# A change to a kernel

A Trainium2 kernel in Tile for eight cores. Each change is traced through the code before it is run; then its result is given, and at the end why.

## The inputs

From the reference program:

~~~python
kernel_name = 'mk_perceiver_d1_seqx_r4_191c13'
~~~

The reference program's inputs, by name, type and shape, before any split over the cores:

~~~text
x: bfloat16 [128, 32, 1024]
ctx_1024: bfloat16 [128, 257, 256]
mask_SxS2_ff0: bfloat16 [32, 257]
L0_attn_Lambda_ri: bfloat16 [64, 2]
L0_attn_p_ri: bfloat16 [64, 2]
L0_attn_q_ri: bfloat16 [64, 2]
L0_attn_Vc_ri: bfloat16 [64, 64, 2]
L0_attn_Ct_ri: bfloat16 [1, 64, 2]
L0_attn_Bp: bfloat16 [64, 1]
L0_attn_D: bfloat16 [1]
L0_attn_log_step: bfloat16 [1]
L0_ffn_A_w: bfloat16 [512, 1024]
L0_ffn_B_w: bfloat16 [1024, 512]
L0_ffn_Wq_w: bfloat16 [16, 1024]
L0_ffn_keys: bfloat16 [64, 16]
~~~

## The kernel

This version passes the check below. Parts that the changes do not touch are left out, as marked.

~~~python
import numpy as np
import ml_dtypes
import concourse.bass as bass
import concourse.tile as tile
from concourse import mybir
from concourse.kernels.custom_comms.operand import DstId, get_peer_info, remote_transfer
from concourse.libnrt import PhysicalAddress
A = mybir.AluOpType
F = mybir.ActivationFunctionType
AX = mybir.AxisListType
f32 = mybir.dt.float32
bf16 = mybir.dt.bfloat16
PSUM = bass.MemoryType.PSUM
NB = 16
NT = 4
EPS = 1e-5
def input_shard_spec():
    c = ("core_a", "core_b", "hbm")
    return {"x": (c, None, None), "ctx_1024": (c, None, None),
            "L0_ffn_A_w": (c, None), "L0_ffn_B_w": (c, None)}
def _consts():
    p = np.arange(128)
# ... lines 23 to 46 left out
def kernel(tc, ins, outs):
    nc = tc.nc
    V, S, T, G = nc.vector, nc.scalar, nc.tensor, nc.gpsimd
# ... lines 50 to 56 left out
    with ExitStack() as es:
        sb1 = es.enter_context(tc.tile_pool(name="sb1", bufs=1))
        sb2 = es.enter_context(tc.tile_pool(name="sb2", bufs=2))
        sb3 = es.enter_context(tc.tile_pool(name="sb3", bufs=3))
        pmm = es.enter_context(tc.tile_pool(name="pmm", bufs=1, space=PSUM))
        pff = es.enter_context(tc.tile_pool(name="pff", bufs=1, space=PSUM))
        p1 = es.enter_context(tc.tile_pool(name="p1", bufs=1, space=PSUM))
        dr = es.enter_context(tc.tile_pool(name="dr", bufs=1, space=bass.MemoryType.DRAM))
        banks = es.enter_context(ExitStack())
        psc = banks.enter_context(tc.tile_pool(name="psc", bufs=2, space=PSUM))
        pq4 = None
        every = sb1.tile([128, 7, NT, 1024], bf16, name="every")
        wall = sb1.tile([128, 8, 1024], bf16, name="wall")
        xf = x[:, :, :].flatten_outer_dims()
        xt = [sb1.tile([128, 1024], bf16, name=f"x{t}") for t in range(NT)]
        cn = []
        def load_ctx(t, parts, extra=None):
            c = sb1.tile([128, 4, 2, 256], bf16, name=f"ctx{t}", tag="cx", bufs=3)
            cn.append(c)
            n = 4 // parts
            for i in range(parts):
                nc.sync.dma_start(
                    out=c[:, i * n:(i + 1) * n].rearrange("p b c f -> p b (c f)"),
                    in_=ctx[t * 4 + i * n:t * 4 + (i + 1) * n, 0:256, :].rearrange("b (p c) f -> p b (c f)", c=2))
                if extra is not None and i == 0:
                    nc.sync.dma_start(out=extra[:], in_=mask[:, :].unsqueeze(0).broadcast_to([4, 32, 257]))
                    nc.sync.dma_start(out=ctl[:], in_=ctx[:, 256, :])
        prm_b = sb1.tile([64, 6], bf16, name="prm_b")
        lam_b = sb1.tile([64, 2], bf16, name="lam_b")
        vc_b = sb1.tile([64, 64, 2], bf16, name="vc_b")
        bp_b = sb1.tile([64, 64], bf16, name="bp_b")
        ls_b = sb1.tile([64, 1], bf16, name="ls_b")
        d_b = sb1.tile([1, 1], bf16, name="d_b")
        cb = sb1.tile([128, 536], bf16, name="cb")
        cf = sb1.tile([128, 640], f32, name="cf")
        ck = sb1.tile([128, 129], f32, name="ck")
        ar = sb1.tile([128, 2], f32, name="ar")
        arall = sb1.tile([128, 8, 2], f32, name="arall")
        warm = sb1.tile([1, 1], f32, name="warm")
        V.memset(warm[:], 0.0)
        v256 = sb1.tile([128, NT, 33], bf16, name="v256")
        V.memset(v256[:], 1.0)
        ctl = sb1.tile([NB, 256], bf16, name="ctl")
        nc.scalar.dma_start(out=xt[0][:, 512:1024], in_=xf[0:128, 512:1024])
        S.activation(warm[:], warm[:], F.Exp)
        nhalf = sb1.tile([128, 1], f32, name="nhalf")
        V.memset(nhalf[:], -0.5)
        mrep = sb1.tile([128, 257], bf16, name="mrep")
# ... lines 105 to 107 left out
        nc.scalar.dma_start(out=vc_b[:], in_=ins["L0_attn_Vc_ri"][:, :, :])
        nc.scalar.dma_start(out=bp_b[:], in_=ins["L0_attn_Bp"][:, :].rearrange("n o -> o n").broadcast_to([64, 64]))
        nc.scalar.dma_start(out=prm_b[:, 0:2], in_=ins["L0_attn_Ct_ri"][0, :, :])
        pid = nc.scalar.partition_id()
        nc.scalar.dma_start(out=ck[:], in_=ck_d[bass.ds(pid, 1), :, :].rearrange("a p f -> (a p) f"))
        nc.gpsimd.dma_start(out=prm_b[:, 2:4], in_=ins["L0_attn_q_ri"][:, :])
        nc.gpsimd.dma_start(out=prm_b[:, 4:6], in_=ins["L0_attn_p_ri"][:, :])
        nc.gpsimd.dma_start(out=lam_b[:], in_=ins["L0_attn_Lambda_ri"][:, :])
        nc.gpsimd.dma_start(out=ls_b[:], in_=ins["L0_attn_log_step"][:].unsqueeze(0).broadcast_to([64, 1]))
        for b, eng in enumerate((nc.sync, nc.scalar, nc.sync, nc.scalar)):
            eng.dma_start(out=v256[32 * b:32 * b + 8, :, 0:32],
                          in_=ctx[:, 256, :].rearrange("(t b) (g d) -> b g t d", b=4, d=32)[b])
        ident = cb[:, 0:128]
        onehot = cb[:, 128:384]
        flip = cb[:, 408:536]
        indk = cb[:, 384:400].rearrange("p (h c) -> p h c", h=2)
        indv = cb[:, 400:408]
        a_s = sb1.tile([80, 1024], bf16, name="a_s")
        b_s = sb1.tile([128, 512], bf16, name="b_s")
        ky = sb1.tile([64, 80], bf16, name="ky")
        nc.sync.dma_start(out=xt[1][:], in_=xf[128:256, :])
        load_ctx(1, 1)
        nc.sync.dma_start(out=cf[:], in_=cf_d[:, :])
        nc.sync.dma_start(out=d_b[:], in_=ins["L0_attn_D"][:].unsqueeze(0))
        nc.sync.dma_start(out=a_s[0:64], in_=ins["L0_ffn_A_w"][:, :])
        nc.sync.dma_start(out=a_s[64:80], in_=ins["L0_ffn_Wq_w"][:, :])
        nc.sync.dma_start(out=ky[:, 64:80], in_=ins["L0_ffn_keys"][:, :])
        nc.sync.dma_start(out=b_s[:], in_=ins["L0_ffn_B_w"][:, :])
        for t in range(2, NT):
            nc.sync.dma_start(out=xt[t][:], in_=xf[t * 128:(t + 1) * 128, :])
            load_ctx(t, 1)
        v33 = [sb1.tile([128, 4, 2, 8, 33], bf16, name=f"v33_{t}") for t in range(2)]
        for t in range(2):
            V.memset(v33[t][:, :, :, :, 32:33], 1.0)
        V.memset(ky[:, 0:64], 0.0)
        ones = sb1.tile([128, 128], bf16, name="ones")
        V.memset(ones[:], 1.0)
        mrows = [sb1.tile([128, 128], bf16, name=f"mrow{i}") for i in range(2)]
        for m in mrows:
            V.memset(m[:], 0.0)
        crow = sb1.tile([128, 1024], bf16, name="crow")
        V.memset(crow[:], 0.0)
        k256 = sb1.tile([128, 2, NB], bf16, name="k256")
        kd = sb1.tile([128, NB, 2, 8], bf16, name="kd")
        def tail_keys():
            ptl = p1.tile([128, 2, NB], bf16, name="ptl", tag="tr")
            for h in range(2):
                T.transpose(ptl[:, h], ctl[:, h * 128:(h + 1) * 128], ident[0:NB, 0:NB])
            V.tensor_copy(k256[:], ptl[:])
            V.tensor_tensor(kd[:], indk.unsqueeze(1).broadcast_to([128, NB, 2, 8]),
                            k256[:].rearrange("p h b -> p b h").unsqueeze(3).broadcast_to([128, NB, 2, 8]), A.mult)
        vd = sb1.tile([128, 2, 8, 33], bf16, name="vd")
        def tails_v(t):
            G.tensor_tensor(vd[:, t % 2], indv.unsqueeze(2).broadcast_to([128, 8, 33]),
                            v256[:, t, :].unsqueeze(1).broadcast_to([128, 8, 33]), A.mult)
        def rstd_of(mv, name, scale=1.0):
            ve = sb3.tile([128, 2], f32, name=name, tag="rstd")
            if scale == 1.0:
                V.tensor_scalar(ve[:, 0:1], mv[:, 1:2], EPS, None, A.add)
            else:
                V.tensor_scalar(ve[:, 0:1], mv[:, 1:2], EPS, scale, A.add, A.mult)
            G.tensor_tensor(ve[:, 1:2], ve[:, 0:1], nhalf[:], A.pow)
            return ve[:, 1:2]
        def stats(src, name):
            st = sb3.tile([128, 2, 6], f32, name=name + "s", tag="bst")
            for i in range(2):
                V.bn_stats(st[:, i], src[:, i * 512:(i + 1) * 512])
            mv = sb3.tile([128, 2], f32, name=name + "m", tag="bmv")
            V.bn_aggr(mv[:], st[:])
            return mv
        rcs = sb1.tile([128, 16, 8], f32, name="rcs")
        xp, qT, et, kT, ex, an, x1T = {}, {}, {}, {}, {}, {}, {}
        qs = {}
        def q_stats(t):
            if t == 0:
                mv = stats(xt[t], f"q{t}")
                rs = rstd_of(mv, f"qr{t}", 32.0)
            xp[t] = sb2.tile([128, 2, 4, 4, 32], bf16, name="xp", bufs=3)
            for h in range(2):
                (V if t == 0 else G).tensor_copy(xp[t][:, h], xt[t][:, h * 512:(h + 1) * 512].rearrange("p (g r d) -> p r g d", g=4, r=4))
            if t:
                mv = stats(xt[t], f"q{t}")
                rs = rstd_of(mv, f"qr{t}", 32.0)
            qs[t] = (mv, rs)
        def q_norm(t):
            mv, rs = qs[t]
            qn = sb2.tile([128, 1024], bf16, name="qn", bufs=1)
            V.tensor_scalar(qn[:], xp[t][:].rearrange("p h r g d -> p (h r g d)"), mv[:, 0:1], rs, A.subtract, A.mult)
            qs[t] = qn
        def q_trans(t):
            pq = p1.tile([128, 2, 4, 128], bf16, name="pq", tag="tr")
            qv = qs[t][:].rearrange("p (h r k) -> p h r k", h=2, r=4)
            for h in range(2):
                for r in range(4):
                    T.transpose(pq[:, h, r], qv[:, h, r], ident)
            qT[t] = sb2.tile([128, 2, 4, 128], bf16, name="qT")
            V.tensor_copy(qT[t][:], pq[:])
        def q_tail(t, safe=False):
            pe = p1.tile([128, 128], f32, name="pe", tag="tr")
            T.matmul(pe[:], lhsT=mrep[0:32, 256:257].broadcast_to([32, 128]), rhs=onehot[0:32, 0:128], start=True,
                     stop=False, skip_group_check=True)
            for h in range(2):
                for bi in range(4):
                    T.matmul(pe[32 * bi:32 * bi + 8, :].rearrange("p (r s) -> p r s", r=4), lhsT=kd[:, 4 * t + bi, h, :],
                             rhs=qT[t][:, h, :, bi * 32:bi * 32 + 32], start=False, stop=(h == 1 and not safe),
                             skip_group_check=True)
            if safe:
                for bi in range(4):
                    T.matmul(pe[32 * bi:32 * bi + 8, :], lhsT=ident[0:8, 0:8], rhs=nmT[4 * t + bi][0:8, :], start=False,
                             stop=True, skip_group_check=True)
            et[t] = sb2.tile([128, 128], bf16, name="et")
            S.activation(et[t][:], pe[:], F.Exp)
        def keys(i):
            t, bi = divmod(i, 4)
            pk = p1.tile([128, 2, 256], bf16, name="pk", tag="tr")
            for h in range(2):
                for c in range(2):
                    T.transpose(pk[:, h, c * 128:(c + 1) * 128], cn[t][:, bi, c, h * 128:(h + 1) * 128], ident)
            kT[i] = sb2.tile([128, 2, 256], bf16, name="kT", bufs=3)
            V.tensor_copy(kT[i][:], pk[:])
        def vals(i):
            t, bi = divmod(i, 4)
            G.tensor_copy(v33[t % 2][:, bi, :, :, 0:32], cn[t][:, bi].rearrange("p c (g d) -> p c g d", d=32))
        pss = {}
        def scores(i, safe=False):
            t, bi = divmod(i, 4)
            ps = [psc.tile([128, 2, 2, 2, 128], f32, name="ps") for _ in range(2)]
            for c in range(2):
                for g in range(4):
                    lo = 32 * g
                    T.matmul(ps[g // 2][:, g % 2, :, c, :], lhsT=mrep[lo:lo + 32, c:256:2],
                             rhs=onehot[lo:lo + 32, :].rearrange("p (h k) -> p h k", h=2),
                             start=(c == 0), stop=False, skip_group_check=True)
            for c in range(2):
                for h in range(2):
                    for g in range(4):
                        lo = 32 * g
                        T.matmul(ps[g // 2][:, g % 2, h, c, :].rearrange("p (r s) -> p r s", r=4),
                                 lhsT=kT[i][lo:lo + 32, h, c * 128:(c + 1) * 128],
                                 rhs=qT[t][lo:lo + 32, h, :, bi * 32:bi * 32 + 32],
                                 start=False, stop=(c == 1 and h == 1 and not safe), skip_group_check=True)
            if safe:
                for c in range(2):
                    for h in range(2):
                        for g in range(4):
                            T.matmul(ps[g // 2][:, g % 2, h, c, :], lhsT=select[:, 4 * h + g, :], rhs=nmT[i][:],
                                     start=False, stop=(c == 1 and h == 1), skip_group_check=True)
            pss[i] = ps
        def expo(i, gp):
            e = sb3.tile([128, 2, 2, 2, 128], bf16, name="e", bufs=4)
            S.activation(e[:], pss[i][gp][:], F.Exp)
            ex[i, gp] = e
        nmT = {}
        select = None
        def max_setup():
            nonlocal select
            select = sb1.tile([128, 8, 128], bf16, name="select", tag="s4a")
            V.tensor_copy(select[:], ident[:, 0:8].unsqueeze(2).broadcast_to([128, 8, 128]))
        def maxes(i):
            t, bi = divmod(i, 4)
            qb = sb1.tile([128, 2, 4, 32], bf16, name="qb", tag="s4b")
            V.tensor_copy(qb[:], qT[t][:, :, :, bi * 32:bi * 32 + 32])
            m8 = sb1.tile([128, 8], f32, name="m8", tag="s4c")
            for h in range(2):
                for g in range(4):
                    lo = 32 * g
                    pm = p1.tile([128, 257], f32, name="pmax", tag="pv")
                    for c in range(2):
                        T.matmul(pm[:, c * 128:(c + 1) * 128], lhsT=onehot[lo:lo + 32, 0:128],
                                 rhs=mrep[lo:lo + 32, c:256:2], start=(c == 0), stop=False, skip_group_check=True)
                    T.matmul(pm[:, 256:257], lhsT=onehot[lo:lo + 32, 0:128], rhs=mrep[lo:lo + 32, 256:257],
                             start=False, stop=False, skip_group_check=True)
                    lq = qb[lo:lo + 32, h].rearrange("p r s -> p (r s)")
                    T.matmul(pm[:, 0:256], lhsT=lq, rhs=kT[i][lo:lo + 32, h, :], start=False, stop=False,
                             skip_group_check=True)
                    T.matmul(pm[:, 256:257], lhsT=lq, rhs=k256[lo:lo + 32, h, i:i + 1], start=False, stop=True,
                             skip_group_check=True)
                    V.tensor_reduce(m8[:, 4 * h + g:4 * h + g + 1], pm[:], AX.X, A.max)
            mb = sb1.tile([128, 8], bf16, name="m8b", tag="s4d")
            V.tensor_scalar(mb[:], m8[:], -1.0, None, A.mult)
            pt = p1.tile([8, 128], bf16, name="pmt", tag="tr")
            T.transpose(pt[:], mb[:], ident)
            nmT[i] = sb1.tile([128, 128], bf16, name=f"nmT{bi}", tag=f"nmT{bi}")
            V.memset(nmT[i][:], 0.0)
            V.tensor_copy(nmT[i][0:8, :], pt[:])
        pvs = {}
        def values(i, gp):
            t, bi = divmod(i, 4)
            if gp == 0:
                pv = pvs[i] = p1.tile([128, 8, 33], f32, name="pv", tag="pv")
                T.matmul(pv[:], lhsT=et[t][32 * bi:32 * bi + 8, :],
                         rhs=vd[32 * bi:32 * bi + 8, t % 2], start=True, stop=False, skip_group_check=True)
            pv = pvs[i]
            for g2 in range(2):
                for h in range(2):
                    g = h * 4 + gp * 2 + g2
                    for c in range(2):
                        T.matmul(pv[:, g, :], lhsT=ex[i, gp][:, g2, h, c, :], rhs=v33[t % 2][:, bi, c, g, :],
                                 start=False, stop=(gp == 1 and g2 == 1 and h == 1 and c == 1),
                                 skip_group_check=True)
            if gp == 0:
                return
            rc = rcs[:, i]
            V.reciprocal(rc, pv[:, :, 32])
            an[i] = sb1.tile([128, 8, 32], bf16, name=f"an{bi}", tag=f"an{bi}", bufs=2)
            V.tensor_tensor(an[i][:], pv[:, :, 0:32], rc.unsqueeze(2).broadcast_to([128, 8, 32]), A.mult)
        toep = sb1.tile([128, 1024], bf16, name="toep")
        def s4_gen():
# ... lines 316 to 318 left out
            eye2 = sb1.tile([64, 128], f32, name="eye2", tag="s4d")
            G.tensor_copy(eye2[:].rearrange("p (c j) -> p c j", c=2),
                          ident[0:64, 0:64].unsqueeze(1).broadcast_to([64, 2, 64]))
            w = sb1.tile([64, 128], f32, name="s4w")
# ... lines 323 to 325 left out
            X = sb1.tile([64, 2, 2], f32, name="s4X")
            Y = sb1.tile([64, 2, 2], f32, name="s4Y")
            V.tensor_reduce(Y[:, 0, :], w[:].rearrange("p (c j) -> p c j", c=2), AX.X, A.add)
            G.tensor_copy(X[:], prm_b[:, 0:4].rearrange("p (a c) -> p a c", a=2))
            G.tensor_copy(Y[:, 1, :], prm_b[:, 4:6])
            prm = sb1.tile([64, 20], f32, name="prm")
            t1 = sb1.tile([64, 2, 2, 2], f32, name="s4t1")
            t2 = sb1.tile([64, 2, 2, 2], f32, name="s4t2")
# ... lines 334 to 337 left out
            vm = prm[:, 0:16].rearrange("p (m a b c) -> p m a b c", m=2, a=2, b=2)
            G.tensor_tensor(vm[:, 0, :, :, 0], t1[:, :, :, 0], t2[:, :, :, 1], A.add)
            G.tensor_tensor(vm[:, 0, :, :, 1], t1[:, :, :, 1], t2[:, :, :, 0], A.subtract)
            G.tensor_copy(vm[:, 1, :, :, 0], vm[:, 0, :, :, 1])
# ... lines 342 to 344 left out
            ex = sb1.tile([64, 1], f32, name="s4ex")
            S.activation(ex[:], ls_b[:], F.Exp, scale=-1.0)
            G.tensor_scalar(prm[:, 18:19], ex[:], 2.0, None, A.mult)
            yield
            kpad = dr.tile([1, 1536], bf16, name="kpad")
            nc.sync.dma_start(out=kpad[:, 0:512], in_=crow[1:2, 0:512])
            pp = pmm.tile([128, 19], f32, name="pp", tag="mm")
            T.matmul(pp[:], lhsT=eye2[:], rhs=prm[:, 0:19], start=True, stop=True)
            pm = sb1.tile([128, 19], f32, name="pm")
            V.tensor_copy(pm[:], pp[:])
            a = sb1.tile([128, 64], f32, name="s4a")
            b = sb1.tile([128, 64], f32, name="s4b")
            c = sb1.tile([128, 64], f32, name="s4c")
            d = sb1.tile([128, 64], f32, name="s4d")
# ... lines 359 to 362 left out
            V.tensor_tensor(c[:], b[:], b[:], A.mult)
            V.tensor_tensor(d[:], d[:], c[:], A.add)
            V.reciprocal(c[:], d[:])
            V.tensor_tensor(a[:], a[:], c[:], A.mult)
            V.tensor_tensor(b[:], b[:], c[:], A.mult)
            yield
            pt = pmm.tile([128, 8], f32, name="pt", tag="mm")
            for ab, part in ((a, slice(0, 8)), (b, slice(8, 16))):
                for h in range(2):
                    lo = 64 * h
                    T.matmul(pt[lo:lo + 64, :], lhsT=ab[lo:lo + 64, :], rhs=pm[lo:lo + 64, part],
                             start=(ab is a), stop=(ab is b), skip_group_check=True)
            ts = sb1.tile([128, 8], f32, name="s4ts")
            z = sb1.tile([128, 14], f32, name="s4z")
            V.tensor_copy(ts[:], pt[:])
            V.memset(z[:, 13:14], -1.0)
            D, N, M, Q, W = (z[:, 2 * j:2 * j + 2] for j in range(5))
            G.tensor_scalar(D, ts[:, 6:8], cosc, None, A.mult)
            G.tensor_scalar(Q, ts[:, 2:4], ts[:, 4:5], None, A.mult)
            G.tensor_scalar(D[:, 0:1], D[:, 0:1], 1.0, None, A.add)
            G.tensor_scalar(W, ts[:, 2:4], ts[:, 5:6], None, A.mult)
            G.tensor_tensor(M, D, D, A.mult)
            G.tensor_tensor(N[:, 0:1], W[:, 1:2], Q[:, 0:1], A.subtract)
            G.tensor_tensor(z[:, 10:11], M[:, 0:1], M[:, 1:2], A.add)
            G.tensor_tensor(N[:, 1:2], W[:, 0:1], Q[:, 1:2], A.add)
            G.tensor_tensor(z[:, 11:12], z[:, 10:11], z[:, 13:14], A.pow)
            G.tensor_scalar(Q, N, D[:, 0:1], None, A.mult)
            G.tensor_scalar(W, N, D[:, 1:2], None, A.mult)
            G.tensor_tensor(z[:, 12:13], z[:, 11:12], cosc, A.mult)
            G.tensor_tensor(M[:, 0:1], W[:, 1:2], Q[:, 0:1], A.subtract)
            G.tensor_tensor(M[:, 1:2], W[:, 0:1], Q[:, 1:2], A.add)
            G.tensor_scalar(M, M, z[:, 12:13], None, A.mult)
            G.tensor_tensor(ar[:], M, ts[:, 0:2], A.subtract)
# ... lines 396 to 399 left out
            pb = sb1.tile([128, 16, 16], f32, name="s4pb")
            V.tensor_tensor(pb[:], ec, arall[:].rearrange("p a b -> p (a b)").unsqueeze(1).broadcast_to([128, 16, 16]),
                            A.mult)
            bs = sb1.tile([128, 16], f32, name="s4bs")
            V.tensor_reduce(bs[:], pb[:], AX.X, A.add)
            yield
            pkk = p1.tile([128, 8], f32, name="pkk", tag="tr")
            T.matmul(pkk[:], lhsT=dc, rhs=bs[:, 0:8], start=True, stop=False)
            T.matmul(pkk[:], lhsT=ds, rhs=bs[:, 8:16], start=False, stop=True)
            ks = sb1.tile([128, 8], f32, name="ks")
            V.tensor_copy(ks[:], pkk[:])
            V.tensor_tensor(ks[0:1, 0:1], ks[0:1, 0:1], d_b[:], A.add)
            kb = sb1.tile([128, 8], bf16, name="kb")
            V.tensor_copy(kb[:], ks[:])
            nc.sync.dma_start(out=kpad[0, 512:1536].rearrange("(p e) -> p e", e=8), in_=kb[:])
            base = kpad[:]
            hank = sb1.tile([128, 1024], bf16, name="hank", tag="s4d")
# ... lines 417 to 419 left out
            cs = sb1.tile([128, 4, 8], f32, name="cs")
            G.tensor_copy(cs[:, 0], kb[:])
            for j, st in enumerate((1, 2, 4)):
                G.tensor_copy(cs[:, j + 1, 0:st], cs[:, j, 0:st])
                G.tensor_tensor(cs[:, j + 1, st:8], cs[:, j, st:8], cs[:, j, 0:8 - st], A.add)
            yield
            pc = pff.tile([128, 1], f32, name="pc", tag="ff")
            T.matmul(pc[:], lhsT=tri, rhs=cs[:, 3, 7:8], start=True, stop=True)
            cr = sb1.tile([128, 1], f32, name="cr")
            S.copy(cr[:], pc[:])
            crb = sb1.tile([128, 8], bf16, name="crb")
            G.tensor_scalar(crb[:], cs[:, 3], cr[:], None, A.add)
            nc.sync.dma_start(out=crow[0:1, :].rearrange("a (p e) -> a p e", e=8), in_=crb[:])
            for h in range(2):
                ph = (p1 if h else pmm).tile([128, 512], f32, name="ph", tag="tr" if h else "mm")
                T.matmul(ph[:], lhsT=flip, rhs=hank[:, h * 512:(h + 1) * 512], start=True, stop=True)
                (V.tensor_copy if h else S.copy)(toep[:, h * 512:(h + 1) * 512], ph[:])
        def conv(po, lhs, h, last=True, part=None):
            n = 0 if part != 1 else 1
            for hh in range(h + 1) if part is None else (part,):
                for r in range(4):
                    off = 512 * (h - hh) - 32 * r
                    if off >= 0:
                        o, w = po[:, :], toep[:, off:off + 512]
                    else:
                        o, w = po[:, -off:512], toep[:, 0:512 + off]
                    T.matmul(o, lhsT=lhs(hh, r), rhs=w, start=(n == 0), stop=(last and hh == h and r == 3),
                             skip_group_check=True)
                    n += 1
        mine = sb1.tile([128, 1024], bf16, name="mine")
        wT = sb1.tile([128, 8, 64], bf16, name="wT")
        def a_rhs(m):
            return wall[:, :, m * 64:(m + 1) * 64]
        def b_rhs(n, h):
            return wall[:, 4 * h:4 * h + 4, 512 + n * 128:512 + (n + 1) * 128]
        def weights_gen():
            am = sb1.tile([80, 1], f32, name="am")
            S.activation(mine[0:80], a_s[:], F.Copy, scale=-1.0 / 1024, accum_out=am[:])
            yield
            V.tensor_scalar(a_s[:], a_s[:], am[:], None, A.add)
            yield
            pw = pff.tile([128, 9, 64], bf16, name="pwa", tag="ff")
            T.transpose(pw[0:80, 8], ky[:], ident[0:64, 0:64])
            for m in range(8):
                T.transpose(pw[:, m], a_s[0:64, m * 128:(m + 1) * 128], ident[0:64, 0:64])
            V.tensor_copy(mine[:, 0:512], pw[:, 0:8].rearrange("p j n -> p (j n)"))
            kyT = sb1.tile([80, 64], bf16, name="kyT")
            V.tensor_copy(kyT[64:80], pw[64:80, 8])
            yield
            pw = pff.tile([128, 4, 128], bf16, name="pwb", tag="ff")
            for n in range(4):
                T.transpose(pw[:, n], b_s[:, n * 128:(n + 1) * 128], ident)
            V.tensor_scalar(mine[:, 512:1024], pw[:].rearrange("p j n -> p (j n)"), 2.0, None, A.mult)
            yield
            pw = pff.tile([128, 8, 64], f32, name="pwt", tag="ff")
            for m in range(8):
                T.matmul(pw[:, m], lhsT=a_s[64:80, m * 128:(m + 1) * 128], rhs=kyT[64:80, :], start=(m == 0),
                         stop=(m == 7), skip_group_check=True)
            V.tensor_copy(wT[:], pw[:])
            yield
            inc = cc.remote_dma_broadcast_einops(wall[:], mine[:], remote_sem=cc.sems[3 * NT + 5],
                                                 repeat="R p f -> S p R f")
            cc.wait_inc(cc.sems[3 * NT + 5], inc, acquire=[wall[:]])
        x2s, st2s = {}, {}
        pend, pend2, pend3, gated = [], [], [], []
        def rest1(t):
            x1 = sb2.tile([128, 2, 4, 128], bf16, name="x1T")
            xv = xp[t][:].rearrange("p h r g d -> p h r (g d)")
            for h in range(2):
                px = pmm.tile([128, 4, 128], f32, name="px", tag="mm")
                for r in range(4):
                    T.matmul(px[:, r, :], lhsT=xv[:, h, r], rhs=ident, start=(r == 0), stop=False,
                             skip_group_check=True)
                for bi in range(4):
                    T.matmul(px[:, :, bi * 32:bi * 32 + 32],
                             lhsT=an[4 * t + bi][:, h * 4:h * 4 + 4, :],
                             rhs=ident.rearrange("p (r s) -> p r s", r=4), start=False, stop=(bi == 3),
                             skip_group_check=True)
                S.copy(x1[:, h], px[:])
                yield
            x1s = sb2.tile([128, 1024], bf16, name="x1s", bufs=2)
            st = sb3.tile([128, 2, 6], f32, name="c_st", tag="bst")
            for h in range(2):
                pi = pmm.tile([128, 512], f32, name="pi", tag="mm")
                pv_ = pi[:].rearrange("p (g r d) -> p r g d", g=4, r=4)
                for r in range(4):
                    T.matmul(pv_[:, r], lhsT=x1[:, h, r, :], rhs=ident.rearrange("p (g d) -> p g d", g=4),
                             start=(r == 0), stop=(r == 3), skip_group_check=True)
                S.copy(x1s[:, h * 512:(h + 1) * 512], pi[:])
                if h == 0:
                    V.bn_stats(st[:, h], x1s[:, h * 512:(h + 1) * 512])
                    yield
            mv = sb3.tile([128, 2], f32, name="c_mv", tag="bmv")
            mb = sb2.tile([128, 1], bf16, name="mb")
            rs = []
            def norm():
                V.bn_stats(st[:, 1], x1s[:, 512:1024])
                V.bn_aggr(mv[:], st[:])
                V.tensor_scalar(mb[:], mv[:, 0:1], -1.0, None, A.mult)
                rs.append(rstd_of(mv, f"cr{t}"))
            pend3.append(norm)
            yield
            while pend3:
                pend3.pop()()
            rs = rs[0]
            x2 = x2s[t] = sb2.tile([128, 1024], bf16, name="x2", bufs=2)
            st2 = sb3.tile([128, 2, 6], f32, name="f_st", tag="bst2", bufs=2)
            for h in range(2):
                p = pmm.tile([128, 512], f32, name="po", tag="mm")
                conv(p, lambda hh, r: x1[:, hh, r, :], h, last=False, part=0)
                if h == 0:
                    pend.append(lambda: mean_row(t, mb))
                yield
                while pend:
                    pend.pop()()
                if h == 1:
                    conv(p, lambda hh, r: x1[:, hh, r, :], h, last=False, part=1)
                T.matmul(p[:], lhsT=mrows[t % 2][:], rhs=crow[:, h * 512:(h + 1) * 512], start=False, stop=True,
                         skip_group_check=True)
                V.scalar_tensor_tensor(x2[:, h * 512:(h + 1) * 512], p[:], rs, x1s[:, h * 512:(h + 1) * 512],
                                       A.mult, A.add)
                if h == 0:
                    V.bn_stats(st2[:, 0], x2[:, 0:512])
                    yield
            st2s[t] = st2
            pend.append(lambda: V.bn_stats(st2[:, 1], x2[:, 512:1024]))
        def rest1_last(t):
            x1 = sb2.tile([128, 2, 4, 128], bf16, name="x1T")
            xv = xp[t][:].rearrange("p h r g d -> p h r (g d)")
            for h in range(2):
                px = pq4.tile([128, 4, 128], f32, name="pxl", tag="qb" if h else "qa")
                for r in range(4):
                    T.matmul(px[:, r, :], lhsT=xv[:, h, r], rhs=ident, start=(r == 0), stop=False,
                             skip_group_check=True)
                for bi in range(4):
                    T.matmul(px[:, :, bi * 32:bi * 32 + 32],
                             lhsT=an[4 * t + bi][:, h * 4:h * 4 + 4, :],
                             rhs=ident.rearrange("p (r s) -> p r s", r=4), start=False, stop=(bi == 3),
                             skip_group_check=True)
                (V.tensor_copy if h else S.copy)(x1[:, h], px[:])
            yield
            x1s = sb2.tile([128, 1024], bf16, name="x1s", bufs=2)
            st = sb3.tile([128, 2, 6], f32, name="c_st", tag="bst")
            pis = []
            for h in range(2):
                pi = pq4.tile([128, 512], f32, name="pil", tag="qd" if h else "qc")
                pis.append(pi)
                pv_ = pi[:].rearrange("p (g r d) -> p r g d", g=4, r=4)
                for r in range(4):
                    T.matmul(pv_[:, r], lhsT=x1[:, h, r, :], rhs=ident.rearrange("p (g d) -> p g d", g=4),
                             start=(r == 0), stop=(r == 3), skip_group_check=True)
                S.copy(x1s[:, h * 512:(h + 1) * 512], pi[:])
            for h in range(2):
                V.bn_stats(st[:, h], pis[h][:])
            mv = sb3.tile([128, 2], f32, name="c_mv", tag="bmv")
            V.bn_aggr(mv[:], st[:])
            mb = sb2.tile([128, 1], bf16, name="mb")
            V.tensor_scalar(mb[:], mv[:, 0:1], -1.0, None, A.mult)
            rs = rstd_of(mv, f"cr{t}")
            yield
            po = [pq4.tile([128, 512], f32, name="pol", tag=q) for q in ("qa", "qb")]
            conv(po[0][:], lambda hh, r: x1[:, hh, r, :], 0, last=False, part=0)
            yield
            conv(po[1][:], lambda hh, r: x1[:, hh, r, :], 1, last=False, part=0)
            yield
            mean_row(t, mb, S.copy)
            conv(po[1][:], lambda hh, r: x1[:, hh, r, :], 1, last=False, part=1)
            yield
            x2 = x2s[t] = sb2.tile([128, 1024], bf16, name="x2", bufs=2)
            for h in range(2):
                T.matmul(po[h][:], lhsT=mrows[t % 2][:], rhs=crow[:, h * 512:(h + 1) * 512], start=False, stop=True,
                         skip_group_check=True)
            for h in range(2):
                V.scalar_tensor_tensor(x2[:, h * 512:(h + 1) * 512], po[h][:], rs, x1s[:, h * 512:(h + 1) * 512],
                                       A.mult, A.add)
        def rest2_end(t, send, bank):
            x2 = x2s[t]
            half = [slice(0, 512), slice(512, 1024)]
            u2T = sb2.tile([128, 8, 128], bf16, name="u2T", bufs=2)
            st2 = st2s.get(t)
            for h in range(2):
                pu = bank["pu"][h]([128, 4, 128], bf16, name="pul")
                for m in range(4):
                    T.transpose(pu[:, m], x2[:, (4 * h + m) * 128:(4 * h + m + 1) * 128], ident)
                if h == 0 and st2 is None:
                    st2 = sb3.tile([128, 2, 6], f32, name="f_st", tag="bst2", bufs=2)
                    for k in range(2):
                        V.bn_stats(st2[:, k], x2[:, half[k]])
                (V.tensor_copy if t == NT - 1 else S.copy)(u2T[:, 4 * h:4 * h + 4], pu[:])
            yield
# ... lines 610 to 612 left out
            s0 = sb2.tile([128, 64], f32, name="s0")
            S.copy(s0[:], psr[:])
            mv2 = sb3.tile([128, 2], f32, name="f_mv", tag="bmv2", bufs=2)
            V.bn_aggr(mv2[:], st2[:])
            rs2 = rstd_of(mv2, f"fr{t}")
            yield
            gt, scale = gate(s0, rs2)
            yield
            pz = bank["pz"]([128, 512], f32, name="pzl")
# ... lines 622 to 624 left out
            zg = sb2.tile([128, 64, 8], bf16, name="zg")
            zf = zg[:].rearrange("p e k -> p (e k)")
            zT = sb2.tile([128, 4, 128], bf16, name="zT")
            pzv = pz[:].rearrange("p (e k) -> p e k", k=8)
            for q in range(2):
                e = slice(32 * q, 32 * q + 32)
                V.scalar_tensor_tensor(zg[:, e], pzv[:, e], scale,
                                       gt[:, e].unsqueeze(2).broadcast_to([128, 32, 8]), A.mult, A.mult)
            yield
            pf = [bank["pf"][h]([128, 512], f32, name="pfl") for h in range(2)]
            own = [h for h in range(2) if h or t < NT - 1]
            for h in own:
                T.matmul(pf[h][:], lhsT=ident, rhs=x2[:, half[h]], start=True, stop=False, skip_group_check=True)
            for q in range(2):
                pzt = bank["pzt"][q]([128, 2, 128], bf16, name="pztl")
# ... lines 640 to 643 left out
            o = sb2.tile([128, 1024], bf16, name="o")
            for q in range(2):
                for h in range(2):
                    for n in range(2 * q, 2 * q + 2):
                        T.matmul(pf[h][:].rearrange("p (r e) -> p r e", r=4), lhsT=zT[:, n], rhs=b_rhs(n, h), start=(n == 0 and h not in own),
                                 stop=(n == 3), skip_group_check=True)
            for h in range(2):
                if h in own:
                    S.copy(o[:, half[h]], pf[h][:])
                else:
                    V.tensor_tensor(o[:, half[h]], pf[h][:], x2[:, half[h]], A.add)
                if t == NT - 1:
                    send(t, o, h, NT - 1 + h)
            if t < NT - 1:
                send(t, o, slice(0, 2), t)
        def mean_row(t, mb, copy=V.tensor_copy):
            pm_ = p1.tile([1, 128], f32, name="pmean", tag="tr")
            T.matmul(pm_[:], lhsT=mb[:], rhs=ident, start=True, stop=True)
            copy(mrows[t % 2][0:1, :], pm_[:])
        def gate(s0, rs2):
            gt, scale = gate2(*gate_exp(*gate1(s0, rs2)))
            return gt, scale
        def gate1(s0, rs2):
            r8 = sb2.tile([128, 16], f32, name="r8")
            s1 = sb2.tile([128, 64], f32, name="s1")
            s2 = sb2.tile([128, 64], f32, name="s2")
            nm = sb2.tile([128, 4], f32, name="nm")
            V.max(r8[:, 0:8], s0[:])
            V.scalar_tensor_tensor(nm[:, 0:1], r8[:, 0:1], -1.0, rs2, A.mult, A.mult)
            V.match_replace(s1[:], r8[:, 0:8], s0[:], -3e38)
            V.max(r8[:, 8:16], s1[:])
            V.match_replace(s2[:], r8[:, 8:16], s1[:], -3e38)
            return s0, rs2, nm, s2
        def gate_exp(s0, rs2, nm, s2):
            eg = sb2.tile([128, 64], f32, name="eg")
            S.activation(eg[:], s0[:], F.Exp, bias=nm[:, 0:1], scale=rs2)
            return eg, nm, s2, rs2
        def gate2(eg, nm, s2, rs2):
            gt = sb2.tile([128, 64], f32, name="gt")
            V.scalar_tensor_tensor(gt[:], s2[:], -3e38, eg[:], A.is_le, A.mult, accum_out=nm[:, 1:2])
            V.reciprocal(nm[:, 2:3], nm[:, 1:2])
            V.tensor_tensor(nm[:, 3:4], nm[:, 2:3], rs2, A.mult)
            return gt, nm[:, 3:4]
        def rest2(t, send):
            x2 = x2s[t]
            while pend:
                pend.pop()()
            u2T = sb2.tile([128, 8, 128], bf16, name="u2T", bufs=2)
            pu = pff.tile([128, 8, 128], bf16, name="pu", tag="ff")
            for m in range(8):
                T.transpose(pu[:, m], x2[:, m * 128:(m + 1) * 128], ident)
            S.copy(u2T[:, 0:4], pu[:, 0:4])
            V.tensor_copy(u2T[:, 4:8], pu[:, 4:8])
            mv2 = sb3.tile([128, 2], f32, name="f_mv", tag="bmv2", bufs=2)
# ... lines 698 to 700 left out
            psr = pff.tile([128, 64], f32, name="psr", tag="ff")
            for m in range(8):
                T.matmul(psr[:], lhsT=u2T[:, m], rhs=wT[:, m], start=(m == 0), stop=(m == 7))
            s0 = sb2.tile([128, 64], f32, name="s0")
            V.tensor_copy(s0[:], psr[:])
            yield
            part = gate1(s0, rs2)
            pend2.append(lambda: gated.append(gate2(*gate_exp(*part))))
            pz = pff.tile([128, 512], f32, name="pz", tag="ff")
            for m in range(4):
                T.matmul(pz[:].rearrange("p (r e) -> p r e", r=8), lhsT=u2T[:, m], rhs=a_rhs(m), start=(m == 0), stop=False)
            yield
            while pend2:
                pend2.pop()()
            gt, scale = gated.pop()
            for m in range(4, 8):
                T.matmul(pz[:].rearrange("p (r e) -> p r e", r=8), lhsT=u2T[:, m], rhs=a_rhs(m), start=False, stop=(m == 7))
            zg = sb2.tile([128, 64, 8], bf16, name="zg")
            V.scalar_tensor_tensor(zg[:], pz[:].rearrange("p (e k) -> p e k", k=8), scale,
                                   gt[:].unsqueeze(2).broadcast_to([128, 64, 8]), A.mult, A.mult)
            yield
            zf = zg[:].rearrange("p e k -> p (e k)")
            pzt = pff.tile([128, 4, 128], bf16, name="pzt", tag="ff")
            for n in range(4):
                T.transpose(pzt[:, n], zf[:, n * 128:(n + 1) * 128], ident)
            zT = sb2.tile([128, 4, 128], bf16, name="zT")
            V.tensor_copy(zT[:], pzt[:])
            yield
            o = sb2.tile([128, 1024], bf16, name="o")
            for h in range(2):
                pf = pff.tile([128, 512], f32, name="pf", tag="ff")
                for n in range(4):
                    T.matmul(pf[:].rearrange("p (r e) -> p r e", r=4), lhsT=zT[:, n], rhs=b_rhs(n, h), start=(n == 0), stop=(n == 3))
                V.tensor_tensor(o[:, h * 512:(h + 1) * 512], pf[:], x2[:, h * 512:(h + 1) * 512], A.add)
                yield
            send(t, o, slice(0, 2), t)
        of = out[:, :, :].flatten_outer_dims().rearrange("(r t p) (h f) -> t p r h f", r=8, p=128, h=2)
        late = []
        total = []
        flags = sb1.tile([128, 8, 1], f32, name="flags")
        redo = nc.dram_tensor("redo", [8, 128, NT * 1024], bf16, kind="Internal")
# ... lines 742 to 745 left out
        with tc.collective(replica_groups=[list(range(8))], shared_outs=[every[:], flags[:], redo[:], wall[:], arall[:]], sems=3 * NT + 7) as cc, \
                tc.manual_schedule():
            def send(t, o, h, k):
                cols = slice(0, 1024) if isinstance(h, slice) else slice(h * 512, (h + 1) * 512)
                pat = of[t].rearrange("p r h f -> p r (h f)")[:, :, cols]
                if k == 0:
                    cc.wait_entry_barrier(synchronizes=[every[:]])
                for arm in tc.SwitchCoreId([mybir.EngineType.Pool], n=128):
                    rank = arm.logical % 8
                    base = arm.logical - rank
                    if rank:
                        peer = get_peer_info(arm.pa, phys[base])
                        cc.remote_dma_fused([remote_transfer(
                            dst_ids=[DstId(rid=phys[base].rid, pnc=phys[base].pnc)],
                            dma_engine_mask=peer.peer_dma_mask, remote_sem=cc.sems[3 * k + (rank > 2) + (rank > 5)].sem,
                            src=o[:, cols], dst=every[:, rank - 1, t, cols])])
                late.append((k, pat, o[:, cols], every[:, :, t, cols]))
            def store():
                while late:
                    k, pat, own, got = late.pop(0)
                    for arm in tc.SwitchCoreId([mybir.EngineType.Pool, mybir.EngineType.SP], n=128):
                        if arm.logical % 8 == 0:
                            nc.sync.dma_start(out=pat[:, 0], in_=own)
                            for far, (lo, hi) in enumerate(((1, 3), (3, 6), (6, 8))):
                                inc = sum(get_peer_info(phys[arm.logical + q], arm.pa).peer_dma_mask.bit_count()
                                          for q in range(lo, hi))
                                cc.wait_inc(cc.sems[3 * k + far], inc, acquire=[got[:, lo - 1:hi - 1]])
                                nc.sync.dma_start(out=pat[:, lo:hi], in_=got[:, lo - 1:hi - 1])
            def nxt(it):
                return next(it, None)
# ... lines 776 to 786 left out
            def s4_step(i, p):
                if (i, p) in s4_at:
                    nxt(s4)
            for i in range(17):
# ... lines 791 to 803 left out
                if live:
                    expo(i, 0)
                while pend2:
                    pend2.pop()()
                nxt(r1)
                if live:
# ... lines 810 to 812 left out
                nxt(r2)
                while pend3:
                    pend3.pop()()
                if bi == (2 if t else 1) and t + 1 < NT:
                    q_norm(t + 1)
# ... lines 818 to 830 left out
                if bi == 0:
# ... lines 832 to 835 left out
                    r2 = rest2(t - 2, send) if 2 <= t < NT else iter(())
                while pend:
                    pend.pop()()
                nxt(r2)
                if i in wts_at:
# ... lines 841 to 851 left out
            pq4 = banks.enter_context(tc.tile_pool(name="pq4", bufs=1, space=PSUM))
            def bank(pool, tag):
                return lambda shape, dtype, name: pool.tile(shape, dtype, name=name, tag=tag)
            mm, ff, tr, pvb = bank(pmm, "mm"), bank(pff, "ff"), bank(p1, "tr"), bank(p1, "pv")
            qa, qb, qc, qd = (bank(pq4, q) for q in ("qa", "qb", "qc", "qd"))
            ra = rest1_last(3)
            r2 = rest2_end(2, send, dict(pu=(ff, mm), psr=tr, pz=ff, pzt=(tr, tr), pf=(pvb, mm)))
            rl = rest2_end(3, send, dict(pu=(qc, qd), psr=tr, pz=qa, pzt=(qc, qd), pf=(qb, ff)))
            nxt(r2)
            c1 = sb1.tile([128, 128], f32, name="c1", tag="s4a")
            c2 = sb1.tile([128, 128], f32, name="c2", tag="s4b")
            bad = sb1.tile([128, 2], f32, name="bad")
            badb = sb1.tile([128, 1], bf16, name="badb")
            rf = rcs[:].rearrange("p i g -> p (i g)")
            V.tensor_scalar(c1[:], rf, 1e-15, None, A.is_ge)
            V.scalar_tensor_tensor(c2[:], rf, 1e15, c1[:], A.is_le, A.mult, accum_out=bad[:, 0:1])
            V.tensor_scalar(badb[:], bad[:, 0:1], -1.0, 128.0, A.mult, A.add)
            nxt(ra)
            nxt(r2)
            pb = p1.tile([128, 1], f32, name="pbad", tag="pv")
            T.matmul(pb[:], lhsT=ones[:], rhs=badb[:], start=True, stop=True)
            V.tensor_copy(bad[:, 1:2], pb[:])
            inc = cc.remote_dma_broadcast_einops(flags[:], bad[:, 1:2], remote_sem=cc.sems[3 * NT + 3],
# ... lines 875 to 888 left out
            fm = sb1.tile([128, 1], f32, name="fm")
            V.tensor_reduce(fm[:], flags[:].rearrange("p r f -> p (r f)"), AX.X, A.max)
            fi = sb1.tile([128, 1], mybir.dt.int32, name="fi")
# ... lines 892 to 901 left out
            psc = banks.enter_context(tc.tile_pool(name="psc2", bufs=2, space=PSUM))
            with tc.If(anybad > 0):
                max_setup()
                del cn[:]
                for t in range(NT):
# ... lines 907 to 925 left out
                    def resend(t, o, h, k):
                        return cc.remote_dma_broadcast_einops(
                            redo[:, :, t * 1024:(t + 1) * 1024], o[:], remote_sem=cc.sems[3 * NT + 4],
                            repeat="R p f -> S R p f")
                    o_t = []
                    for _ in rest2(t, lambda *a: o_t.append(a)):
                        pass
                    total.append(resend(*o_t[0]))
                cc.wait_inc(cc.sems[3 * NT + 4], sum(total), acquire=[redo[:, :, :]])
                for t in range(NT):
# ... lines 936 to 938 left out
~~~

## The check

Each version is built for the chip and then run in the instruction-level simulator with its race detector on. The run must end, and the outputs must be finite and agree with the reference within bounds. A version can fail by a data race, a semaphore race, a deadlock, NaN or inf, wrong values, a read of memory that it has not written, or a refusal by the build. The simulator fills memory that was never written with NaN and refuses most reads of bytes that still belong to an earlier tile. Tile gives a tile its slot at its first write; tiles of one tag take their slots in the order in which the code first writes them, while other ready work may be reordered; a deadlock over slots is found when the kernel is built.

## Change 1, to the kernel above

~~~diff
--- before.py
+++ after.py
@@ -146,6 +146,7 @@
         for m in mrows:
             V.memset(m[:], 0.0)
         crow = sb1.tile([128, 1024], bf16, name="crow")
+        ncr = sb1.tile([128, 1024], bf16, name="ncr")
         V.memset(crow[:], 0.0)
         k256 = sb1.tile([128, 2, NB], bf16, name="k256")
         kd = sb1.tile([128, NB, 2, 8], bf16, name="kd")
@@ -498,6 +499,7 @@
                 S.copy(x1[:, h], px[:])
                 yield
             x1s = sb2.tile([128, 1024], bf16, name="x1s", bufs=2)
+            x1m = sb1.tile([128, 1024], f32, name="x1m")
             st = sb3.tile([128, 2, 6], f32, name="c_st", tag="bst")
             for h in range(2):
                 pi = pmm.tile([128, 512], f32, name="pi", tag="mm")
@@ -510,13 +512,21 @@
                     V.bn_stats(st[:, h], x1s[:, h * 512:(h + 1) * 512])
                     yield
             mv = sb3.tile([128, 2], f32, name="c_mv", tag="bmv")
-            mb = sb2.tile([128, 1], bf16, name="mb")
+            ms = sb2.tile([128, 1], f32, name="ms")
             rs = []
+            if t == 0:
+                for h in range(2):
+                    pc = pmm.tile([128, 512], f32, name="pcr", tag="mm")
+                    T.matmul(pc[:], lhsT=ones[0:1, :], rhs=crow[0:1, h * 512:(h + 1) * 512], start=True, stop=True)
+                    S.activation(ncr[:, h * 512:(h + 1) * 512], pc[:], F.Copy, scale=-1.0)
             def norm():
                 V.bn_stats(st[:, 1], x1s[:, 512:1024])
                 V.bn_aggr(mv[:], st[:])
-                V.tensor_scalar(mb[:], mv[:, 0:1], -1.0, None, A.mult)
                 rs.append(rstd_of(mv, f"cr{t}"))
+                G.tensor_tensor(ms[:], mv[:, 0:1], rs[0], A.mult)
+                for h in range(2):
+                    c = slice(h * 512, (h + 1) * 512)
+                    G.scalar_tensor_tensor(x1m[:, c], ncr[:, c], ms[:], x1s[:, c], A.mult, A.add)
             pend3.append(norm)
             yield
             while pend3:
@@ -526,17 +536,11 @@
             st2 = sb3.tile([128, 2, 6], f32, name="f_st", tag="bst2", bufs=2)
             for h in range(2):
                 p = pmm.tile([128, 512], f32, name="po", tag="mm")
-                conv(p, lambda hh, r: x1[:, hh, r, :], h, last=False, part=0)
-                if h == 0:
-                    pend.append(lambda: mean_row(t, mb))
+                conv(p, lambda hh, r: x1[:, hh, r, :], h, last=(h == 0), part=0)
                 yield
-                while pend:
-                    pend.pop()()
                 if h == 1:
-                    conv(p, lambda hh, r: x1[:, hh, r, :], h, last=False, part=1)
-                T.matmul(p[:], lhsT=mrows[t % 2][:], rhs=crow[:, h * 512:(h + 1) * 512], start=False, stop=True,
-                         skip_group_check=True)
-                V.scalar_tensor_tensor(x2[:, h * 512:(h + 1) * 512], p[:], rs, x1s[:, h * 512:(h + 1) * 512],
+                    conv(p, lambda hh, r: x1[:, hh, r, :], h, part=1)
+                V.scalar_tensor_tensor(x2[:, h * 512:(h + 1) * 512], p[:], rs, x1m[:, h * 512:(h + 1) * 512],
                                        A.mult, A.add)
                 if h == 0:
                     V.bn_stats(st2[:, 0], x2[:, 0:512])
~~~

### Trace

1. The diff, hunk by hunk.
 - Hunk 1 adds `ncr`, [128, 1024] bf16 in `sb1`, 2048 B per partition, not memset.
 - Hunk 2 adds `x1m`, [128, 1024] f32 in `sb1`, 4096 B, bufs=1, taken once per `rest1` call.
 - Hunk 3 replaces bf16 `mb` by f32 `ms`. At `t == 0` it adds two matmuls into `pcr` (`pmm`, tag "mm") from `ones[0:1, :]` and `crow[0:1, ...]`, and two ACT copies into `ncr`. `norm` gains one `G.tensor_tensor` and two `G.scalar_tensor_tensor` into `x1m`.
 - Hunk 4 drops `mean_row`, a pop of `pend` and the `mrows`/`crow` matmul, sets the stop flags on `conv`, and adds `x1m` where `x1s` was added.

2. Does the algebra hold? Before, p = conv + (-mean)·crow and x2 = p·rs + x1s. Now `ncr` = -crow, `ms` = mean·rs, and x1m = -crow·mean·rs + x1s. Then conv·rs + x1m gives the same x2. Negating bf16 values is exact, and the mean is no longer rounded to bf16. The formula is equal, with slightly less rounding.

3. Are the `pcr` matmuls legal? `ones[0:1, :]` is [1, 128] and `crow[0:1, 0:512]` is [1, 512], so K=1 and the output is [128, 512] f32, 2048 B. The Trainium skill's PSUM page caps a matmul output at one 2 KiB bank, which is met exactly. Both operands are bf16 at partition 0. `start=True, stop=True` makes each a complete group. Row 0 alone feeds the product; the old form used all 128 rows, but only row 0 of `mrows` was nonzero. Nothing is lost.

4. Can the "mm" slot lock? First writes run `pi` h=0, `pi` h=1, `pcr` 0, `pcr` 1, `po` 0. `pi` h=1 is read only by `S.copy(x1s...)`, issued before `pcr` 0; each `pcr` is read by its ACT copy, issued immediately after its matmul. No later instruction is needed to free a slot, so the chain advances. For t=1 and 2 the sequence is the old one.

5. Who writes `crow[0:1]`, and when? `V.memset(crow[:], 0.0)` comes first, then in the last segment of `s4_gen`: `nc.sync.dma_start(out=crow[0:1, :]..., in_=crb[:])`. The new read must be written after that DMA in code order, or `ncr` captures zeros. Segments of `rest1(0)`: 1 px0, 2 px1, 3 pi0, 4 pi1 and now the `crow` read, 5 conv h=0, 6 the old `crow` read. The read moved two segments earlier.

6. Is there a printed bound? Segment 5 reads `toep`, written in that same last `s4_gen` segment, after the `crow` DMA. So in the passing kernel that segment is written before segment 5. The new read sits in segment 4, one `nxt(r1)` earlier. Only a placement of the last `s4` step between those two calls would make `ncr` zero. The `s4_at` table and part of the loop are left out, so this stays unsettled; the window is one `nxt(r1)` wide.

7. If the step precedes segment 4, is the DMA awaited? Tile tracks the write to `crow` and makes the matmul wait for the completion semaphore. PE may stall on the DMA, but the DMA needs `crb`, Pool, and `pc` on PE, all issued earlier. There is no cycle.

8. Does the closure `norm` see the right names? `rs` is a list when `norm` runs from `pend3`, either in the main loop or in `while pend3`. `rs = rs[0]` is executed only afterwards. `h` and `c` inside `norm` are its own locals. `ms`, `mv`, `x1m` and `ncr` are bound before `pend3.append(norm)`. For t=0 the ACT writes of `ncr` precede the append. For t=1 and 2 the same tile is read, unchanged.

9. Pool operands: `ncr` and `x1s` bf16, `ms` f32 [128, 1], `x1m` f32, all SBUF, all starting at partition 0. PSUM is untouched, as the skill requires of GpSimd. `scalar_tensor_tensor` on Pool is new to the printed code; the Trainium skill does not say which engines accept it, while the two-input elementwise form is ordinary Pool work. A small refusal risk remains. Neighbouring Pool instructions `rstd_of` and `G.tensor_tensor(ms...)` use the same partitions per core, so the Q7 cross-core hazard does not arise, and Tile adds the waits besides.

10. Is the single `x1m` slot safe? Tile 0 is written by `norm` of t=0 and read by the two `V.scalar_tensor_tensor` of t=0. `norm` of t=1 writes the next tile only after release, and the old reads are issued before it, provided one `rest1` finishes before the next reaches `norm`. Seven yields give eight segments per tile. The yield count did not change, so the calls that finished a generator before finish it still.

11. Stop flags. `conv(..., h, last=(h == 0), part=0)`: for h=0, r=3 stops on `po[:, 96:512]`. For h=1, part 0 has `last=False`, and part 1 stops at hh=1, r=3. `skip_group_check=True` is set throughout, and `start` is on n=0, which writes all 512 columns and clears the bank's `has_written` bits. For part 1 n begins at 1, so no second clear occurs. The skill says `last_mm` has no observable effect, so the uncovered first 96 columns read correctly.

12. The removed pop of `pend`. It served `mean_row` and any leftover `bn_stats`. The closure `V.bn_stats(st2[:, 1], ...)` is appended at the end of `rest1`; the printed main loop and the start of `rest2` still run `while pend`. `rest1_last` calls `mean_row` itself with its own `mb`, and `mrows[1]` keeps its memset zeros in rows 1 to 127.

13. Space grows by about 6 KiB. The printed tiles, `every` at 57344 B and `wall` at 16384 B foremost, come to roughly 187 KB, against about 208 KiB usable; the left-out tiles are unknown but the margin is wide. The recovery branch's call to `rest1` is in left-out lines.

14. Forecast: the riskiest new access is the early read of `crow[0:1, ...]`. The `toep` dependency of the following segment bounds it to within one call, without fully closing it. Should it fail, `ncr` would be zero and finite wrong values would follow. The other accesses close on tracked dependencies, the unchanged yield count, and an equal formula. A pass is the likelier outcome.

Verdict before the run: it passes the check (chance of passing: 69 in 100).

### Result

The version was refused by the build.

~~~text
ValueError: I-935: Engine Pool is invalid for TensorScalarPtr instruction. Must be DVE. A scalar_tensor_tensor runs only on the Vector engine (DVE), and the compiler refuses the program. Use nc.vector.scalar_tensor_tensor
~~~

## Trying a fix

Message I-935 says that a TensorScalarPtr instruction was given to Pool, while scalar_tensor_tensor runs only on the Vector engine. Step 9 raised this as a small risk but did not settle it. The change's only such line is in norm: G.scalar_tensor_tensor(x1m[:, c], ...), issued for two halves per tile. Every other printed scalar_tensor_tensor is on V. The G.tensor_tensor into ms is a different instruction, like the existing Pool calls. The repair must keep ncr * ms + x1s in x1m on a permitted engine. V keeps the fused form, both halves and the f32 result, and needs no scratch tile, unlike a split into two Pool instructions.

~~~diff
--- before.py
+++ after.py
@@ -527,5 +527,5 @@
                 for h in range(2):
                     c = slice(h * 512, (h + 1) * 512)
-                    G.scalar_tensor_tensor(x1m[:, c], ncr[:, c], ms[:], x1s[:, c], A.mult, A.add)
+                    V.scalar_tensor_tensor(x1m[:, c], ncr[:, c], ms[:], x1s[:, c], A.mult, A.add)
             pend3.append(norm)
             yield
~~~

The refused instruction moves to the engine that the message names, and its SBUF operands all start at partition 0. V waits for Pool's ms, which depends only on earlier V work, so no cycle arises, and no space is added. The refusal may have hidden the early read of crow: were the last s4 step issued after it, ncr would hold zeros and the values would be wrong. That placement is unprinted, but a pass is likelier. Chance of passing: 76 in 100.

The patched version passed the check.

The run confirms that the engine was the fault, and shows no fault from the early `crow` read or the single `x1m` slot; the patched version was not run on a chip. The patch cures the fault, but gives up doing the two `x1m` updates on Pool beside Vector work. "needs no scratch tile, unlike a split into two Pool instructions" is false: the product could be held in `x1m`. "which depends only on earlier V work" is too narrow: `ms` also needs `rs`, which Pool computes with `A.pow` in `rstd_of`. That work does not wait for the moved instruction either, so no cycle arises.

## Why change 1 failed

`scalar_tensor_tensor`, which combines a tensor with a scalar and then with a second tensor, may be issued only on the Vector engine. The rule comes from the build's message, whatever the shapes, dtypes and memories of the operands. Before the change the final sum with `x1s` was already one `V.scalar_tensor_tensor`, and the compute instructions printed on `G` were `tensor_tensor`, `tensor_scalar` and `tensor_copy`.

On a chip. The build refuses this version, so no program exists and nothing reaches a chip.

The trace in hindsight. Step 9 reached the faulty line and let it through: "`scalar_tensor_tensor` on Pool is new to the printed code", then "A small refusal risk remains". It leaned on ordinary two-input elementwise work on Pool, which does not vouch for the fused form. The printed code gave a sign: before the change each printed `scalar_tensor_tensor` was on `V`. That pattern alone proves no refusal, but it left the engine open. Step 14 then ranked the `crow` read first and closed the other accesses on "tracked dependencies". The risk of step 9 belonged at the head, since a refusal is met before any run.

The `crow` read that steps 6 and 14 left open did no harm in the patched version: its outputs agree with the reference. The count of step 10 holds: two yields in the `px` loop, one after `pi` h=0, one after `pend3.append(norm)`, two after `conv` and one after the first half of `x2`, which makes seven yields and eight segments.

To carry over. When a change moves or adds an operation on Pool, check that exact instruction against the engine: `scalar_tensor_tensor` is refused there, although this kernel's `tensor_scalar` and `tensor_tensor` calls are accepted.
